# A change to a kernel

A Trainium2 kernel in raw Bass for eight cores. Each change is traced through the code before it is run; then its result is given, and at the end why.

## The inputs

From the reference program:

~~~python
kernel_name = 'mk_adj_resnorm_d1_adj_r2_348090'
_drawn_inputs = setup_inputs
def setup_inputs(seed: int=0):
    np.random.seed(seed)
    _w = jnp.asarray
    def _rec_inputs():
        import jax
        import jax.numpy as jnp
        _gk = jax.random.key(seed)
        x = -9.806e-05 + 1 * jax.random.normal(jax.random.fold_in(_gk, 1), (8192, 128), jnp.float32)
        _w = (1.0 + jnp.arange(8192, dtype=jnp.float32)) ** (-0.5)
        _w = _w / _w.mean()
        _pij = jnp.clip(0.00195312 * _w[:, None] * _w[None, :], 0.0, 1.0)
        _a = jax.random.uniform(jax.random.fold_in(_gk, 2), (8192, 8192)) < _pij
        _a = jnp.logical_or(_a, jnp.eye(8192, dtype=bool))
        _af = _a.astype(jnp.float32)
        adj = _af
        return (x, adj)
    x, adj = _rec_inputs()
    def _L0_gnn_setup():
        import jax, jax.numpy as jnp
        import numpy as np
        N, F_IN, HEADS, F_OUT = (2048, 128, 4, 32)
        DENSITY = 0.05
        key = jax.random.key(seed)
        k_x, k_adj, k_w, k_as, k_ad, k_b = jax.random.split(key, 6)
        x = jax.random.normal(k_x, (N, F_IN), dtype=jnp.float32)
        adj = (jax.random.uniform(k_adj, (N, N)) < DENSITY).astype(jnp.float32)
        adj = jnp.maximum(adj, jnp.eye(N, dtype=jnp.float32))
        weight = jax.random.normal(k_w, (HEADS * F_OUT, F_IN), dtype=jnp.float32) * 0.1
        att_src = jax.random.normal(k_as, (1, HEADS, F_OUT), dtype=jnp.float32) * 0.1
        att_dst = jax.random.normal(k_ad, (1, HEADS, F_OUT), dtype=jnp.float32) * 0.1
        bias = jax.random.normal(k_b, (HEADS * F_OUT,), dtype=jnp.float32) * 0.1
        return {'x': x, 'adj_matrix': adj, 'weight': weight, 'att_src': att_src, 'att_dst': att_dst, 'bias': bias}
    _L0_gnn_all = _L0_gnn_setup()
    _L0_gnn_in = {k: v for k, v in _L0_gnn_all.items() if k in ('weight', 'att_src', 'att_dst', 'bias')}
    del _L0_gnn_all
    return {'x': x, 'adj': adj, 'L0_gnn_weight': _L0_gnn_in['weight'], 'L0_gnn_att_src': _L0_gnn_in['att_src'], 'L0_gnn_att_dst': _L0_gnn_in['att_dst'], 'L0_gnn_bias': _L0_gnn_in['bias']}
def setup_inputs(seed=0):
    import zlib
    import numpy as np
    out = dict(_drawn_inputs(seed))
    spreads = {}
    factors = {}
    for name, (base, spread) in spreads.items():
        noise = np.random.default_rng([zlib.crc32(name.encode()), seed]).standard_normal(out[name].shape)
        drawn = base * np.exp(spread * noise) if base else spread * noise
        out[name] = jnp.asarray(drawn.astype(out[name].dtype))
    for name, factor in factors.items():
        out[name] = (out[name] * factor).astype(out[name].dtype)
    return out
~~~

## The kernel

This version passes the check below.

~~~python
from contextlib import ExitStack
import numpy as np
import concourse.bass as bass
from concourse import mybir
ALU = mybir.AluOpType
ACT = mybir.ActivationFunctionType
AX = mybir.AxisListType
F32 = mybir.dt.float32
F16 = mybir.dt.float16
BF16 = mybir.dt.bfloat16
F8 = mybir.dt.float8e4
P = 128
NCORES = 8
ADJ8 = 1.875
STEEP = 2.0 ** 30
FEATURE_SCALE = 2.0 ** 15
LEAK = 0.2
EPS = 1e-5
TPB = 4
RING = 16
ROUND = 4
CHUNK = 8
PIECE = 8
VALS = 3
EARLY_STEPS = 4
HIGH_LAG = 2
EDGES_LAG = 2
LAST_PART = 2
LAST_BY_TILE = 8
EMPTIED = {3: (0,), 4: (1,), 5: (2,), 6: (3,)}
AFTER_SUMS = (20, 26, 32)
CUT = 2.0 ** -6
GROUPS = ((0, 1), (1, 2), (2, 4), (4, 8))
PE_ORDER = "p0 s0 d0 d1 s1 d2 s2 d3 s3 s4 s5 s6 s7 t p1 b p2 p3 p4 p5 p6 p7".split()
ACT_ORDER = "S p0 d0 d1 c0 d2 c1 d3 c2 c3 E p1 e0 q p2 p3 h0 p4 h1 e1 p5 p6 e2 p7 e3 S".split()
DVE_ORDER = "l0 l1 t0 l2 l3 l4 l5 l6 l7 a c0 b c1 g c2 c3 w0 m0 m1 t1 r1 k0 w1 t2 r2 c4 c5 w2 t3 r3 c6 w3".split()
VECTOR_EARLY = 7
PREPARED = 2
FIRST_HEADS = (2, 2, 2, 2, 1, 1, 2, 2)
ACT_HEADS = ((2, 2, 2, 2, 2, 2, 2, 3), (2, 2, 3))
def gat_resnorm(nc, xT, x_own, adj, w_nat_in, w_t_in, att_src, att_dst, bias, out):
    K, N = xT.shape
    ND = x_own.shape[0]
    HEADS, FO = att_src.shape[1], att_src.shape[2]
    HF = HEADS * FO
    EXT = HF + 2 * HEADS
    NT, DT = N // P, ND // P
    IB, NB = TPB * P, DT // TPB
    NR, NCH, NPIECE = NT // ROUND, NT // CHUNK, 2 * NT // PIECE
    ALL = NB * NT
    V = FO + 1
    HALF = 2 * V
    SPAN = 2 * HALF
    PARTS = 3 * HEADS
    SUMS = PARTS * V
    BANK = 512
    PER_BANK = BANK // EXT
    NH = ND // BANK
    assert K == P and HF == P and ND == CHUNK * P and HEADS == 4 and SUMS <= BANK and 2 * TPB == 8 and IB == BANK
    assert NCH == 8 and HEADS * NT <= 256 and EXT <= 136
    assert RING == NCH * NB and NT % RING == 0 and RING % ROUND == 0
    with ExitStack() as ctx:
        def sb(name, shape, dt=F32):
            return ctx.enter_context(nc.sbuf_tensor(name, shape, dt))
        def sem(name):
            return ctx.enter_context(nc.semaphore(name))
        ps = ctx.enter_context(nc.psum_tensor("ps", [P, 8, BANK], F32))
        feat = sb("feat", [P, NT, HEADS, SPAN], F16)
        adj_f = sb("adj_f", [P, RING, IB])
        masks = sb("masks", [P, RING, IB])
        hs = sb("hs", [P, NT, EXT])
        d_rows = sb("d_rows", [P, HEADS, ND])
        val = sb("val", [P, VALS, PIECE * HF])
        s_all = sb("s_all", [P, NT, HEADS])
        wgt = sb("wgt", [P, 2, NT, HEADS])
        wgt_n = sb("wgt_n", [P, 2, NT, HEADS])
        w_s16 = sb("w_s16", [P, HEADS], BF16)
        w_abs = sb("w_abs", [P, HF + HEADS])
        x_max = sb("x_max", [P, NCH])
        size_w = sb("size_w", [P, HEADS])
        slack_w = sb("slack_w", [P, HEADS])
        ref_s = sb("ref_s", [P, HEADS])
        d_rel = sb("d_rel", [P, DT, HEADS])
        q_own = sb("q_own", [P, DT, HEADS])
        part_max = sb("part_max", [P, HEADS + 1])
        row_max = sb("row_max", [HEADS + 1, 1])
        diag_max = sb("diag_max", [HEADS + 1, HEADS + 1])
        glob = sb("glob", [P, HEADS + 1])
        head_size = sb("head_size", [P, HEADS])
        inv_size = sb("inv_size", [P, HEADS])
        ident = sb("ident", [P, P])
        ones = sb("ones", [P, P])
        head_mask = sb("head_mask", [P, HEADS])
        w_nat = sb("w_nat", [P, K])
        att = sb("att", [P, 2])
        att_cols = sb("att_cols", [P, 8])
        w_ext = sb("w_ext", [P, EXT])
        w_rep = sb("w_rep", [P, HEADS, P])
        xb = sb("xb", [P, DT, HF])
        bias_rows = sb("bias_rows", [P, HF])
        inv_den = sb("inv_den", [P, DT, HEADS])
        stats = sb("stats", [P, DT, 6])
        mean_var = sb("mean_var", [P, DT, 2])
        var_eps = sb("var_eps", [P, DT])
        rstd = sb("rstd", [P, DT])
        minus_half = sb("minus_half", [P, DT])
        x_cols = adj_f[:, :, :].rearrange("p (c r) n -> p c (r n)", c=NCH)
        x16 = adj_f[:, :, :].bitcast(BF16).rearrange("p (c r) (n k) -> p c (r n) k", c=NCH, k=2)[:, :, :, 1]
        h_of = hs[:, :, 0:HF].rearrange("p t (h f) -> p t h f", h=HEADS)
        s_of = hs[:, :, HF:HF + HEADS]
        d_of = hs[:, 0:DT, HF + HEADS:EXT]
        LATE = HEADS * V
        hs_flat = hs[:, :, :].rearrange("p t k -> p (t k)")
        part = lambda n, width: hs_flat[:, n * TPB * LATE:n * TPB * LATE + TPB * width]
        sums = part(0, SUMS).rearrange("p (t q v) -> p t q v", t=TPB, v=V)
        main = part(3, LATE).rearrange("p (t h v) -> p t h v", t=TPB, h=HEADS)
        tail = part(4, LATE).rearrange("p (t h v) -> p t h v", t=TPB, h=HEADS)
        y = part(5, 2 * HF).rearrange("p (b t k) -> p b t k", b=2, t=TPB)
        by_head = sums[:, :, 0:2 * HEADS, :].rearrange("p t (h q) v -> p t h q v", q=2)
        m_f8 = masks[:, :, :].bitcast(F8).rearrange("p r (n h) -> p r n h", h=4)
        a_f8 = adj_f[:, :, :].bitcast(F8).rearrange("p r (n h) -> p r n h", h=4)
        rough = ps[:, 7, 0:HEADS * NT]
        att_psum = ps[:, 7, 0:2 * HEADS]
        w_sums = ps[:, 6, 0:HF + HEADS]
        max_rows = ps[0:HEADS + 1, 6, 0:P]
        max_all = ps[:, 6, P:P + HEADS + 1]
        w_in = sem("w_in")
        att_in = sem("att_in")
        x_in = [sem(f"x_in{c}") for c in range(NCH)]
        own_in = sem("own_in")
        consts = sem("consts")
        w_psum = sem("w_psum")
        w_ready = sem("w_ready")
        att_ready = sem("att_ready")
        rel_ready = sem("rel_ready")
        d_rel_ready = sem("d_rel_ready")
        q_ready = sem("q_ready")
        proj_psum = sem("proj_psum")
        hs_copied = sem("hs_copied")
        d_psum = sem("d_psum")
        d_copied = sem("d_copied")
        x_maxed = sem("x_maxed")
        rough_psum = sem("rough_psum")
        s_ready = sem("s_ready")
        prep = sem("prep")
        max_psum = sem("max_psum")
        exps = sem("exps")
        wgt_ready = sem("wgt_ready")
        val_ready = sem("val_ready")
        high_done = sem("high_done")
        rest_done = sem("rest_done")
        den_done = sem("den_done")
        adj_in = [sem(f"adj_in{r}") for r in range(RING // ROUND)]
        cmp_s = sem("cmp_s")
        cmp_v = sem("cmp_v")
        masks_ready = sem("masks_ready")
        tile_used = sem("tile_used")
        sums_done = sem("sums_done")
        psum_free = sem("psum_free")
        epi = sem("epi")
        xb_ready = sem("xb_ready")
        mv_ready = sem("mv_ready")
        rstd_step = sem("rstd_step")
        norm_done = sem("norm_done")
        stored = sem("stored")
        def group_of(jt):
            return next(g for g, (first, end) in enumerate(GROUPS) if first * CHUNK <= jt < end * CHUNK)
        def act_heads(i):
            if i < len(FIRST_HEADS):
                return FIRST_HEADS[i]
            of_block = ACT_HEADS[i // NT]
            return of_block[i % len(of_block)]
        PARTS_OF = [[slice(0, TPB)]] * (NB - 1) + [[slice(t, t + LAST_PART) for t in range(0, TPB, LAST_PART)]]
        FIRST_PART = [sum(len(p) for p in PARTS_OF[:b]) for b in range(NB)]
        def emptied_after(i):
            if i < NT:
                return ()
            return EMPTIED.get(i % NT, ())
        def piece(n):
            return slice(n // 2 * PIECE, (n // 2 + 1) * PIECE), n % 2, val[:, n % VALS, :].rearrange(
                "p (t h f) -> p t h f", t=PIECE, h=HEADS)
        def columns(tiles, level, kind):
            first = kind * HALF + level * V
            return feat[:, tiles, :, first:first + FO]
        def pieces_at(i):
            if i % (PIECE // 2) or i < EARLY_STEPS:
                return ()
            n = PREPARED + (i - EARLY_STEPS) // (PIECE // 2)
            return (n,) if n < NPIECE else ()
        block = ctx.enter_context(nc.Block())
        @block.sync
        def _(sp):
            sp.dma_start(w_nat[:, :], w_nat_in).then_inc(w_in, 16)
            sp.dma_start(w_ext[:, 0:HF], w_t_in).then_inc(w_in, 16)
            for c in range(NCH):
                sp.dma_start(x_cols[:, c, :], xT[:, c * CHUNK * P:(c + 1) * CHUNK * P]).then_inc(x_in[c], 16)
            def store(b, p):
                tiles = PARTS_OF[b][p]
                first = (b * TPB + tiles.start) * P
                sp.wait_ge(norm_done, FIRST_PART[b] + p + 1)
                sp.dma_start(out[first:first + (tiles.stop - tiles.start) * P, :].rearrange("(t p) k -> p t k", p=P),
                             y[:, b % 2, tiles, :]).then_inc(stored, 16)
            for r in range(NB * NR):
                b, jt = divmod(r * ROUND, NT)
                slot = r * ROUND % RING
                if r < RING // ROUND:
                    sp.wait_ge(proj_psum, (r + 1) * ROUND * NCH // RING)
                    sp.wait_ge(x_maxed, (r + 1) * ROUND * NCH // RING)
                    sp.wait_ge(rough_psum, (r + 1) * ROUND * NCH // RING)
                    if r == 0:
                        sp.wait_ge(d_psum, HEADS * NH)
                else:
                    sp.wait_ge(tile_used, (r + 1) * ROUND - RING)
                sp.dma_start(adj_f[:, slot:slot + ROUND, :],
                             adj[jt * P:(jt + ROUND) * P, b * IB:(b + 1) * IB].rearrange("(j p) n -> p j n", p=P)
                             ).then_inc(adj_in[slot // ROUND], 16)
            for b in range(NB):
                for p in range(len(PARTS_OF[b])):
                    store(b, p)
            sp.wait_ge(stored, 16 * (FIRST_PART[NB - 1] + len(PARTS_OF[NB - 1])))
        @block.gpsimd
        def _(gp):
            gp.memset(ident[:, :], 0.0).then_inc(consts, 1)
            gp.memset(head_mask[:, :], 0.0).then_inc(consts, 1)
            gp.memset(ones[:, :], 1.0).then_inc(consts, 1)
            gp.memset(minus_half[:, :], -0.5).then_inc(consts, 1)
            gp.wait_ge(consts, 4)
            gp.affine_select(out=head_mask[:, :], in_=head_mask[:, :], compare_op=ALU.is_gt, fill=1.0,
                             base=0, pattern=[[FO, HEADS]], channel_multiplier=-1).then_inc(consts, 1)
            gp.affine_select(out=ident[:, :], in_=ident[:, :], compare_op=ALU.not_equal, fill=1.0,
                             base=0, pattern=[[-1, P]], channel_multiplier=1).then_inc(consts, 1)
            gp.wait_ge(consts, 6)
            gp.affine_select(out=head_mask[:, :], in_=head_mask[:, :], compare_op=ALU.is_gt, fill=0.0,
                             base=FO, pattern=[[FO, HEADS]], channel_multiplier=-1).then_inc(consts, 1)
            gp.wait_ge(own_in, 32)
            gp.tensor_tensor(xb[:, :, :], xb[:, :, :],
                             bias_rows[:, :].rearrange("p (a n) -> p a n", a=1).to_broadcast([P, DT, HF]),
                             ALU.add).then_inc(xb_ready, 1)
            for n in range(NPIECE):
                tiles, kind, v = piece(n)
                gp.wait_ge(high_done, n + 1)
                gp.tensor_tensor(columns(tiles, 1, kind), v, columns(tiles, 0, kind), ALU.subtract).then_inc(rest_done, 1)
            for b in range(NB):
                for p, tiles in enumerate(PARTS_OF[b]):
                    k = FIRST_PART[b] + p
                    gp.wait_ge(mv_ready, k + 1)
                    gp.tensor_scalar(var_eps[:, tiles], mean_var[:, tiles, 1], EPS, 1.0, ALU.add, ALU.mult).then_inc(rstd_step, 1)
                    gp.wait_ge(rstd_step, 2 * k + 1)
                    gp.tensor_tensor(rstd[:, tiles], var_eps[:, tiles], minus_half[:, tiles], ALU.pow).then_inc(rstd_step, 1)
        @block.tensor
        def _(pe):
            pe.wait_ge(w_in, 32)
            pe.wait_ge(att_ready, 1)
            pe.matmul(att_psum, w_nat[:, :], att_cols[:, :], start=True, stop=True).then_inc(w_psum, 1)
            pe.wait_ge(w_ready, 3)
            pe.matmul(w_sums, ones[:, :], w_abs[:, :], start=True, stop=True).then_inc(w_psum, 1)
            def rough_terms(c):
                pe.wait_ge(x_in[c], 16)
                if c == 0:
                    pe.wait_ge(w_ready, 4)
                for t in range(CHUNK):
                    place = (c * CHUNK + t) * HEADS
                    mm = pe.matmul(rough[:, place:place + HEADS], x16[:, c, t * P:(t + 1) * P], w_s16[:, :],
                                   start=True, stop=True)
                mm.then_inc(rough_psum, 1)
            def project(c):
                pe.wait_ge(x_in[c], 16)
                if c == 1:
                    pe.wait_ge(d_copied, HEADS * NH)
                if c >= 2:
                    pe.wait_ge(hs_copied, c - 1)
                for t in range(CHUNK):
                    bank, place = 3 * (c % 2) + t // PER_BANK, t % PER_BANK * EXT
                    mm = pe.matmul(ps[:, bank, place:place + EXT], x_cols[:, c, t * P:(t + 1) * P], w_ext[:, :],
                                   start=True, stop=True)
                mm.then_inc(proj_psum, 1)
            def destination_rows(h):
                for half in range(NH):
                    n = h * NH + half
                    if n >= 3:
                        pe.wait_ge(d_copied, n - 2)
                    pe.matmul(ps[:, 3 + n % 3, :], w_rep[:, h, :], x_cols[:, 0, half * BANK:(half + 1) * BANK],
                              start=True, stop=True).then_inc(d_psum, 1)
            def turn_largest(_):
                pe.wait_ge(prep, 2)
                pe.transpose(max_rows, part_max[:, :], ident[:, :]).then_inc(max_psum, 1)
            def spread_largest(_):
                pe.wait_ge(prep, 4)
                pe.matmul(max_all, ones[0:HEADS + 1, :], diag_max[:, :], start=True, stop=True).then_inc(max_psum, 1)
            for what in PE_ORDER:
                {"s": rough_terms, "p": project, "d": destination_rows, "t": turn_largest, "b": spread_largest}[what[0]](
                    int(what[1:] or 0))
            def products(b, jt, t):
                slot, nodes = jt % RING, slice(t * P, (t + 1) * P)
                first, last = jt == 0, jt == NT - 1
                for h in range(3):
                    pe.matmul(ps[:, 2 * t, h * SPAN:(h + 1) * SPAN], m_f8[:, slot, nodes, h], feat[:, jt, h, :],
                              start=first and h == 0, stop=last and h == 2, skip_group_check=True)
                pe.matmul(ps[:, 2 * t + 1, 0:SPAN], m_f8[:, slot, nodes, 3], feat[:, jt, 3, :],
                          start=first, stop=False, skip_group_check=True)
                mm = pe.matmul(ps[:, 2 * t + 1, SPAN:SPAN + HEADS * HALF], a_f8[:, slot, nodes, 3],
                               feat[:, jt, :, HALF:SPAN], start=False, stop=last, skip_group_check=True)
                if last:
                    mm.then_inc(sums_done, 1)
                elif t == TPB - 1:
                    mm.then_inc(tile_used, 1)
            def tile_ready(b, jt):
                if jt % ROUND == 0:
                    pe.wait_ge(masks_ready, b * NR + jt // ROUND + 1)
                if b == 0 and jt % PIECE == 0:
                    pe.wait_ge(rest_done, 2 * (jt // PIECE) + 2)
                    for g, (first, _) in enumerate(GROUPS):
                        if jt == first * CHUNK:
                            pe.wait_ge(den_done, 2 * (g + 1))
            pe.wait_ge(hs_copied, NCH)
            pe.wait_ge(prep, 5)
            for b in range(NB):
                by_tile = LAST_BY_TILE if b == NB - 1 else ROUND
                for t in range(TPB):
                    if b > 0:
                        pe.wait_ge(psum_free, (b - 1) * TPB + t + 1)
                    for jt in range(ROUND):
                        if t == 0:
                            tile_ready(b, jt)
                        products(b, jt, t)
                    if b > 0 and t == 0:
                        pe.wait_ge(sums_done, b * TPB)
                        pe.sem_inc(tile_used, 1)
                for jt in range(ROUND, NT - by_tile):
                    tile_ready(b, jt)
                    for t in range(TPB):
                        products(b, jt, t)
                for t in range(TPB):
                    for jt in range(NT - by_tile, NT):
                        if t == 0:
                            tile_ready(b, jt)
                        products(b, jt, t)
        @block.scalar
        def _(act):
            with nc.allow_non_contiguous_dma(reason="two columns of 128 values"):
                act.dma_start(att[:, 0:1], att_src.rearrange("a h (f o) -> (a h f) o", o=1)).then_inc(att_in, 16)
                act.dma_start(att[:, 1:2], att_dst.rearrange("a h (f o) -> (a h f) o", o=1)).then_inc(att_in, 16)
            def compare(i):
                b, jt = divmod(i, NT)
                if i >= RING:
                    act.wait_ge(tile_used, i - RING + 1)
                if b == 0:
                    act.wait_ge(s_ready, group_of(jt) + 1)
                if i < CHUNK:
                    act.wait_ge(d_copied, act_heads(i) * NH)
                if i == CHUNK:
                    act.wait_ge(d_copied, HEADS * NH)
                for h in range(act_heads(i)):
                    op = act.activation(m_f8[:, i % RING, :, h], d_rows[:, h, b * IB:(b + 1) * IB], ACT.Sigmoid,
                                        bias=s_all[:, jt, h:h + 1], saturate=False)
                op.then_inc(cmp_s, 1)
            def high(n):
                tiles, kind, v = piece(n)
                act.wait_ge(val_ready, n + 1)
                act.activation(columns(tiles, 0, kind), v, ACT.Copy).then_inc(high_done, 1)
            def copy_projected(c):
                act.wait_ge(proj_psum, c + 1)
                for b, first in enumerate(range(0, CHUNK, PER_BANK)):
                    n = min(PER_BANK, CHUNK - first)
                    op = act.activation(hs[:, c * CHUNK + first:c * CHUNK + first + n, :],
                                        ps[:, 3 * (c % 2) + b, 0:n * EXT].rearrange("p (t k) -> p t k", t=n), ACT.Copy)
                op.then_inc(hs_copied, 1)
            def copy_row(h):
                for half in range(NH):
                    n = h * NH + half
                    act.wait_ge(d_psum, n + 1)
                    act.activation(d_rows[:, h, half * BANK:(half + 1) * BANK], ps[:, 3 + n % 3, :],
                                   ACT.Copy).then_inc(d_copied, 1)
            def exponentials(g):
                tiles = slice(GROUPS[g][0] * CHUNK, GROUPS[g][1] * CHUNK)
                act.wait_ge(rel_ready, g + 1)
                act.activation(wgt[:, 0, tiles, :], s_of[:, tiles, :], ACT.Exp, scale=1.0 / STEEP)
                act.activation(wgt[:, 1, tiles, :], s_of[:, tiles, :], ACT.Exp, scale=LEAK / STEEP).then_inc(exps, 1)
            def own_exponentials(_):
                act.wait_ge(d_rel_ready, 1)
                act.activation(q_own[:, :, :], d_rel[:, :, :], ACT.Exp, scale=(1.0 - LEAK) / STEEP).then_inc(q_ready, 1)
            act.dma_start(xb[:, :, :], x_own.rearrange("(t p) k -> p t k", p=P)).then_inc(own_in, 16)
            act.dma_start(bias_rows[:, :], bias.rearrange("(a n) -> a n", a=1).to_broadcast([P, HF])).then_inc(own_in, 16)
            def load_table(func):
                return lambda _: act.preload_act_table(func)
            for what in ACT_ORDER:
                {"S": load_table(ACT.Sigmoid), "E": load_table(ACT.Exp), "p": copy_projected, "d": copy_row,
                 "e": exponentials, "q": own_exponentials, "h": high, "c": compare}[what[0]](int(what[1:] or 0))
            for i in range(EARLY_STEPS, ALL):
                compare(i)
                for n in pieces_at(i - HIGH_LAG):
                    high(n)
        @block.vector
        def _(dve):
            dve.wait_ge(att_in, 32)
            dve.wait_ge(consts, 7)
            dve.tensor_scalar(att_cols[:, 0:HEADS], head_mask[:, :], att[:, 0:1], STEEP, ALU.mult, ALU.mult)
            dve.tensor_scalar(att_cols[:, HEADS:8], head_mask[:, :], att[:, 1:2], STEEP, ALU.mult, ALU.mult).then_inc(att_ready, 1)
            dve.wait_ge(w_psum, 1)
            dve.wait_ge(w_in, 32)
            dve.tensor_copy(w_ext[:, HF:EXT], att_psum).then_inc(w_ready, 1)
            dve.tensor_copy(w_s16[:, :], att_psum[:, 0:HEADS]).then_inc(w_ready, 1)
            dve.wait_ge(w_ready, 1)
            dve.tensor_reduce(w_abs[:, :], w_ext[:, 0:HF + HEADS].rearrange("p (k o) -> p k o", o=1), AX.X, ALU.max,
                              apply_absolute_value=True).then_inc(w_ready, 1)
            dve.tensor_copy(w_rep[:, :, :], att_psum[:, HEADS:8].rearrange("p (h o) -> p h o", o=1)
                            .to_broadcast([P, HEADS, P])).then_inc(w_ready, 1)
            dve.wait_ge(w_psum, 2)
            dve.tensor_reduce(size_w[:, :], w_sums[:, 0:HF].rearrange("p (h f) -> p h f", h=HEADS), AX.X, ALU.max)
            dve.tensor_scalar(slack_w[:, :], w_sums[:, HF:HF + HEADS], CUT, None, ALU.mult).then_inc(w_ready, 1)
            def compare(i):
                b, jt = divmod(i, NT)
                if i >= RING:
                    dve.wait_ge(tile_used, i - RING + 1)
                if b == 0:
                    dve.wait_ge(s_ready, group_of(jt) + 1)
                if i == 0:
                    dve.wait_ge(d_copied, HEADS * NH)
                for h in range(act_heads(i), HEADS):
                    op = dve.tensor_scalar(m_f8[:, i % RING, :, h], d_rows[:, h, b * IB:(b + 1) * IB],
                                           s_all[:, jt, h:h + 1], 0.0, ALU.add, ALU.is_gt, saturate=False)
                op.then_inc(cmp_v, 1)
            def keep_edges(r):
                first = r * ROUND
                slots = slice(first % RING, first % RING + ROUND)
                dve.wait_ge(cmp_v, first + ROUND)
                dve.wait_ge(cmp_s, first + ROUND)
                dve.wait_ge(adj_in[first % RING // ROUND], 16 * (first // RING + 1))
                dve.tensor_tensor(masks[:, slots, :], masks[:, slots, :], adj_f[:, slots, :], ALU.min).then_inc(masks_ready, 1)
            def multiply(n):
                tiles, kind, v = piece(n)
                if n >= VALS:
                    dve.wait_ge(rest_done, n - VALS + 1)
                dve.tensor_tensor(v, h_of[:, tiles, :, :],
                                  wgt_n[:, kind, tiles, :].rearrange("p t (h o) -> p t h o", o=1)
                                  .to_broadcast([P, PIECE, HEADS, FO]), ALU.mult).then_inc(val_ready, 1)
            def terms(g):
                tiles = slice(GROUPS[g][0] * CHUNK, GROUPS[g][1] * CHUNK)
                dve.wait_ge(hs_copied, GROUPS[g][1])
                dve.tensor_copy(s_all[:, tiles, :], s_of[:, tiles, :]).then_inc(s_ready, 1)
            def relative(g):
                n = (GROUPS[g][1] - GROUPS[g][0]) * CHUNK
                tiles = slice(GROUPS[g][0] * CHUNK, GROUPS[g][1] * CHUNK)
                dve.wait_ge(s_ready, g + 1)
                dve.tensor_tensor(s_of[:, tiles, :], s_all[:, tiles, :],
                                  ref_s[:, :].rearrange("p (a h) -> p a h", a=1).to_broadcast([P, n, HEADS]),
                                  ALU.subtract).then_inc(rel_ready, 1)
            def weights(g):
                n = (GROUPS[g][1] - GROUPS[g][0]) * CHUNK
                tiles = slice(GROUPS[g][0] * CHUNK, GROUPS[g][1] * CHUNK)
                last = feat[:, tiles, :, :].rearrange("p t h (k c) -> p k t h c", k=2)
                dve.wait_ge(exps, g + 1)
                for kind in range(2):
                    op = dve.scalar_tensor_tensor(out=wgt_n[:, kind, tiles, :], in0=wgt[:, kind, tiles, :],
                                                  scalar=FEATURE_SCALE,
                                                  in1=inv_size[:, :].rearrange("p (a h) -> p a h", a=1)
                                                  .to_broadcast([P, n, HEADS]), op0=ALU.mult, op1=ALU.mult)
                op.then_inc(wgt_ready, 1)
                for kind in range(2):
                    op = dve.tensor_scalar(last[:, kind, :, :, FO], wgt[:, kind, tiles, :], FEATURE_SCALE, None, ALU.mult)
                op.then_inc(den_done, 1)
                dve.wait_ge(den_done, 2 * g + 1)
                for kind in range(2):
                    op = dve.scalar_tensor_tensor(out=last[:, kind, :, :, V + FO], in0=wgt[:, kind, tiles, :],
                                                  scalar=FEATURE_SCALE, in1=last[:, kind, :, :, FO],
                                                  op0=ALU.mult, op1=ALU.subtract)
                op.then_inc(den_done, 1)
                dve.wait_ge(wgt_ready, g + 1)
            def largest(c):
                dve.wait_ge(x_in[c], 16)
                dve.tensor_reduce(x_max[:, c:c + 1], x_cols[:, c, :], AX.X, ALU.max,
                                  apply_absolute_value=True).then_inc(x_maxed, 1)
            def maxima(_):
                dve.wait_ge(rough_psum, NCH)
                dve.tensor_reduce(part_max[:, 0:HEADS], rough.rearrange("p (t h) -> p h t", h=HEADS), AX.X,
                                  ALU.max).then_inc(prep, 1)
                dve.wait_ge(x_maxed, NCH)
                dve.tensor_reduce(part_max[:, HEADS:HEADS + 1], x_max[:, :], AX.X, ALU.max).then_inc(prep, 1)
            def maxima_of_all(_):
                dve.wait_ge(max_psum, 1)
                dve.tensor_reduce(row_max[:, :], max_rows, AX.X, ALU.max).then_inc(prep, 1)
                dve.wait_ge(prep, 3)
                dve.tensor_scalar(diag_max[:, :], ident[0:HEADS + 1, 0:HEADS + 1], row_max[:, 0:1], None,
                                  ALU.mult).then_inc(prep, 1)
            def references(_):
                dve.wait_ge(max_psum, 2)
                dve.tensor_copy(glob[:, :], max_all).then_inc(prep, 1)
                dve.wait_ge(prep, 5)
                dve.wait_ge(w_ready, 5)
                dve.scalar_tensor_tensor(out=ref_s[:, :], in0=slack_w[:, :], scalar=glob[:, HEADS:HEADS + 1],
                                         in1=glob[:, 0:HEADS], op0=ALU.mult, op1=ALU.add).then_inc(prep, 1)
                dve.tensor_scalar(head_size[:, :], size_w[:, :], glob[:, HEADS:HEADS + 1], 1e-30, ALU.mult,
                                  ALU.max).then_inc(prep, 1)
                dve.wait_ge(prep, 7)
                relative(0)
                dve.reciprocal(inv_size[:, :], head_size[:, :]).then_inc(prep, 1)
                dve.tensor_tensor(d_rel[:, :, :], d_of, ref_s[:, :].rearrange("p (a h) -> p a h", a=1)
                                  .to_broadcast([P, DT, HEADS]), ALU.add).then_inc(d_rel_ready, 1)
                dve.wait_ge(prep, 8)
            for what in DVE_ORDER:
                {"t": terms, "r": relative, "w": weights, "m": multiply, "c": compare, "k": keep_edges,
                 "l": largest, "a": maxima, "b": maxima_of_all, "g": references}[what[0]](int(what[1:] or 0))
            def take_sums(b, t):
                dve.wait_ge(sums_done, b * TPB + t + 1)
                for bank in range(2):
                    q = slice(PARTS // 2 * bank, PARTS // 2 * (bank + 1))
                    op = dve.tensor_reduce(sums[:, t, q, :],
                                           ps[:, 2 * t + bank, 0:SUMS].rearrange("p (q l v) -> p q v l", l=2, v=V),
                                           AX.X, ALU.add)
                op.then_inc(psum_free, 1)
            EPI = 8
            def attention(b, p):
                tiles, k = PARTS_OF[b][p], FIRST_PART[b] + p
                n = tiles.stop - tiles.start
                dve.wait_ge(psum_free, b * TPB + tiles.stop)
                if k == 0:
                    dve.wait_ge(q_ready, 1)
                for t in range(tiles.start, tiles.stop):
                    op = dve.scalar_tensor_tensor(out=tail[:, t, :, :], in0=sums[:, t, 2 * HEADS:PARTS, :],
                                                  scalar=1.0 / ADJ8, in1=by_head[:, t, :, 1, :],
                                                  op0=ALU.mult, op1=ALU.subtract)
                op.then_inc(epi, 1)
                for t in range(tiles.start, tiles.stop):
                    op = dve.tensor_tensor(main[:, t, :, :], by_head[:, t, :, 0, :],
                                           q_own[:, b * TPB + t, :].rearrange("p (h o) -> p h o", o=1)
                                           .to_broadcast([P, HEADS, V]), ALU.mult)
                op.then_inc(epi, 1)
                dve.wait_ge(epi, k * EPI + 2)
                dve.tensor_tensor(main[:, tiles, :, :], main[:, tiles, :, :], tail[:, tiles, :, :],
                                  ALU.add).then_inc(epi, 1)
                dve.wait_ge(epi, k * EPI + 3)
                dve.reciprocal(inv_den[:, tiles, :], main[:, tiles, :, FO]).then_inc(epi, 1)
                dve.wait_ge(epi, k * EPI + 4)
                dve.tensor_tensor(inv_den[:, tiles, :], inv_den[:, tiles, :],
                                  head_size[:, :].rearrange("p (a h) -> p a h", a=1).to_broadcast([P, n, HEADS]),
                                  ALU.mult).then_inc(epi, 1)
                dve.wait_ge(epi, k * EPI + 5)
                dve.tensor_tensor(y[:, b % 2, tiles, :].rearrange("p t (h f) -> p t h f", h=HEADS),
                                  main[:, tiles, :, 0:FO],
                                  inv_den[:, tiles, :].rearrange("p t (h o) -> p t h o", o=1)
                                  .to_broadcast([P, n, HEADS, FO]), ALU.mult).then_inc(epi, 1)
            def residual_stats(b, p):
                tiles, k = PARTS_OF[b][p], FIRST_PART[b] + p
                if k == 0:
                    dve.wait_ge(xb_ready, 1)
                dve.wait_ge(epi, k * EPI + 6)
                own = slice(b * TPB + tiles.start, b * TPB + tiles.stop)
                dve.tensor_tensor(y[:, b % 2, tiles, :], y[:, b % 2, tiles, :], xb[:, own, :], ALU.add).then_inc(epi, 1)
                dve.wait_ge(epi, k * EPI + 7)
                for t in range(tiles.start, tiles.stop):
                    op = dve.bn_stats(stats[:, t, :], y[:, b % 2, t, :])
                op.then_inc(epi, 1)
                dve.wait_ge(epi, k * EPI + 8)
                if b > 0 and p == 0:
                    dve.wait_ge(rstd_step, 2 * k)
                for t in range(tiles.start, tiles.stop):
                    op = dve.bn_aggr(mean_var[:, t, :], stats[:, t, :])
                op.then_inc(mv_ready, 1)
            def normalise(b, p):
                tiles, k = PARTS_OF[b][p], FIRST_PART[b] + p
                dve.wait_ge(rstd_step, 2 * k + 2)
                for t in range(tiles.start, tiles.stop):
                    op = dve.tensor_scalar(y[:, b % 2, t, :], y[:, b % 2, t, :], mean_var[:, t, 0:1], rstd[:, t:t + 1],
                                           ALU.subtract, ALU.mult)
                op.then_inc(norm_done, 1)
            for i in range(EARLY_STEPS, ALL):
                if i >= VECTOR_EARLY:
                    compare(i)
                if i % ROUND == EDGES_LAG - 1 and i >= EARLY_STEPS + ROUND:
                    keep_edges(i // ROUND - 1)
                for n in pieces_at(i):
                    multiply(n)
                for t in emptied_after(i):
                    take_sums(i // NT - 1, t)
                if i // NT > 0:
                    if i % NT == AFTER_SUMS[0]:
                        attention(i // NT - 1, 0)
                    if i % NT == AFTER_SUMS[1]:
                        residual_stats(i // NT - 1, 0)
                    if i % NT == AFTER_SUMS[2]:
                        normalise(i // NT - 1, 0)
            keep_edges(NB * NR - 1)
            b, parts = NB - 1, PARTS_OF[NB - 1]
            for p, tiles in enumerate(parts):
                for t in range(tiles.start, tiles.stop):
                    take_sums(b, t)
                attention(b, p)
                residual_stats(b, p)
            for p in range(len(parts)):
                normalise(b, p)
def kernel(x, adj, L0_gnn_weight, L0_gnn_att_src, L0_gnn_att_dst, L0_gnn_bias):
    import concourse.bacc as bacc
    from concourse.bass_utils import run_bass_kernel_spmd
    x, adj, weight = np.asarray(x), np.asarray(adj), np.asarray(L0_gnn_weight)
    rows = x.shape[0] // NCORES
    shared = {"in_w_nat": weight, "in_w_t": np.ascontiguousarray(weight.T), "in_att_src": np.asarray(L0_gnn_att_src),
              "in_att_dst": np.asarray(L0_gnn_att_dst), "in_bias": np.asarray(L0_gnn_bias)}
    in_maps = []
    for core in range(NCORES):
        own = slice(core * rows, (core + 1) * rows)
        x_c = np.roll(x, -core * rows, axis=0)
        in_maps.append({"in_xT": np.ascontiguousarray(x_c.T), "in_x_own": np.ascontiguousarray(x[own]),
                        "in_adj": np.roll(np.ascontiguousarray(adj[:, own]), -core * rows, axis=0), **shared})
    nc = bacc.Bacc("TRN2", target_bir_lowering=False, num_devices=NCORES)
    names = ["xT", "x_own", "adj", "w_nat", "w_t", "att_src", "att_dst", "bias"]
    args = [nc.dram_tensor("in_" + n, in_maps[0]["in_" + n].shape, mybir.dt.from_np(in_maps[0]["in_" + n].dtype), kind="ExternalInput").ap()
            for n in names]
    out = nc.dram_tensor("out_rows", (rows, x.shape[1]), F32, kind="ExternalOutput").ap()
    gat_resnorm(nc, *args, out)
    r = run_bass_kernel_spmd(nc, in_maps, core_ids=list(range(NCORES)))
    return np.concatenate([r.results[core]["out_rows"] for core in range(NCORES)], axis=0)
~~~

## The check

Each version is built for the chip and then run in the instruction-level simulator with its race detector on. The run must end, and the outputs must be finite and agree with the reference within bounds. A version can fail by a data race, a semaphore race, a deadlock, NaN or inf, wrong values, a read of memory that it has not written, or a refusal by the build. The simulator fills memory that was never written with NaN and refuses most reads of bytes that still belong to an earlier tile.

## Change 1, to the kernel above

~~~diff
--- before.py
+++ after.py
@@ -236,10 +236,19 @@
             gp.tensor_tensor(xb[:, :, :], xb[:, :, :],
                              bias_rows[:, :].rearrange("p (a n) -> p a n", a=1).to_broadcast([P, DT, HF]),
                              ALU.add).then_inc(xb_ready, 1)
+            def multiply(n):
+                tiles, kind, v = piece(n)
+                gp.wait_ge(wgt_ready, group_of(tiles.start) + 1)
+                gp.wait_ge(rest_done, n - VALS + 1)
+                gp.tensor_tensor(v, h_of[:, tiles, :, :],
+                                 wgt_n[:, kind, tiles, :].rearrange("p t (h o) -> p t h o", o=1)
+                                 .to_broadcast([P, PIECE, HEADS, FO]), ALU.mult).then_inc(val_ready, 1)
             for n in range(NPIECE):
                 tiles, kind, v = piece(n)
                 gp.wait_ge(high_done, n + 1)
                 gp.tensor_tensor(columns(tiles, 1, kind), v, columns(tiles, 0, kind), ALU.subtract).then_inc(rest_done, 1)
+                if VALS <= n + 2 < NPIECE:
+                    multiply(n + 2)
             for b in range(NB):
                 for p, tiles in enumerate(PARTS_OF[b]):
                     k = FIRST_PART[b] + p
@@ -429,8 +438,6 @@
                 dve.tensor_tensor(masks[:, slots, :], masks[:, slots, :], adj_f[:, slots, :], ALU.min).then_inc(masks_ready, 1)
             def multiply(n):
                 tiles, kind, v = piece(n)
-                if n >= VALS:
-                    dve.wait_ge(rest_done, n - VALS + 1)
                 dve.tensor_tensor(v, h_of[:, tiles, :, :],
                                   wgt_n[:, kind, tiles, :].rearrange("p t (h o) -> p t h o", o=1)
                                   .to_broadcast([P, PIECE, HEADS, FO]), ALU.mult).then_inc(val_ready, 1)
@@ -569,7 +576,8 @@
                 if i % ROUND == EDGES_LAG - 1 and i >= EARLY_STEPS + ROUND:
                     keep_edges(i // ROUND - 1)
                 for n in pieces_at(i):
-                    multiply(n)
+                    if n < VALS:
+                        multiply(n)
                 for t in emptied_after(i):
                     take_sums(i // NT - 1, t)
                 if i // NT > 0:
~~~

### Trace

**Step 1. The hunks.**
- Hunk 1 adds a `multiply(n)` to the gpsimd stream. It waits on `wgt_ready` and `rest_done`, reads `hs` and `wgt_n`, writes `val[:, n % 3]` and increments `val_ready`. It is called as `multiply(n + 2)` after each subtraction when `VALS <= n + 2 < NPIECE`.
- Hunk 2 removes the `rest_done` wait from the vector `multiply`.
- Hunk 3 limits the vector loop's `multiply(n)` to `n < VALS`.

**Step 2. Sizes and coverage.** N = 8192 gives NT = 64, DT = 8, NB = 2, NPIECE = 2·64/8 = 16. In gpsimd, n = 0 gives 2, which fails `VALS <= n + 2`. Then n = 1 gives piece 3, n = 7 gives 9, n = 13 gives 15, and n = 14 gives 16, which is refused. On the vector engine, `m0` and `m1` of `DVE_ORDER` make pieces 0 and 1, and `pieces_at(4)` makes n = 2. Each piece is produced once, for sixteen increments of `val_ready`. The count is complete.

**Step 3. Operands.** The new gpsimd operation takes two float32 SBUF inputs and a float32 SBUF output of shape [128, 8, 4, 32], the weights being broadcast. No PSUM is touched, which is the access the Trainium skill's GPSIMD page forbids. The names `h_of`, `wgt_n`, `piece`, `group_of` and `val_ready` all exist in the enclosing scope. Legal.

**Step 4. Are `wgt_n` and `hs` ready for gpsimd?** Piece 3 covers tiles 8 to 15, kind 1. `group_of(8)` is 1, so the wait is `wgt_ready >= 2`. `weights(1)` increments it on the second `scalar_tensor_tensor`, after both kinds are issued on the vector FIFO. `weights(g)` follows `terms(g)`, which waited for `hs_copied`, so the features are ordered too. Piece 9 covers tiles 32 to 39, group 3, and waits for 4. Piece 15 covers 56 to 63, also group 3. These reads are covered.

**Step 5. Is the slot free when gpsimd writes?** Piece 3 writes slot 0. The wait is `rest_done >= 1`, set by the subtraction of piece 0, and that subtraction had waited `high_done >= 1`, so the scalar reader of slot 0 is finished too. Piece 9 also writes slot 0 and waits for 7, the subtraction of piece 6. Piece 15 waits for 13, the subtraction of piece 12. The semaphore wait also covers the Q7 cores, which program order alone does not. Slot reuse closes.

**Step 6. Does the removed vector wait matter?** The vector engine now makes only pieces 0, 1 and 2, in slots 0, 1 and 2, each for the first time. The old guard `if n >= VALS` was never true for these. Nothing is lost for the slots.

**Step 7. Who increments `val_ready`, and in what order?** The semaphore now has two producers. The consumer is `act.wait_ge(val_ready, n + 1)`, which treats the value as the number of pieces finished in index order.
- Values 1 and 2: gpsimd's first increment follows its subtraction 1, which waits `high_done >= 2`, and that follows `val_ready >= 2`. Only pieces 0 and 1 can have counted. Safe.
- Value 3: is vector piece 2 ordered before gpsimd piece 3? The gpsimd path needs `high_done >= 2`, `wgt_ready >= 2` and `rest_done >= 1`. In `DVE_ORDER`, `w1` raises `wgt_ready` to 2, and then `t2 r2 c4 c5 w2 t3 r3 c6 w3` follow. Only after these does the loop at i = 4 reach `multiply(2)`. None of the three gpsimd waits refers to piece 2.
- Reverse direction: does vector `multiply(2)` wait for anything from gpsimd? Its `rest_done` wait does not exist for n = 2, and none of the intervening `DVE_ORDER` items waits for gpsimd work after subtraction 1.

The two increments are unordered in both directions.

**Step 8. The schedule by hand.** The scalar order has `h0 p4 h1 e1 p5 p6 e2 p7 e3 S`. After `h1`, `high_done` is 2. gpsimd subtracts piece 1. `e1` lets the vector engine run `w1`, `wgt_ready` becomes 2, and gpsimd starts piece 3. Piece 3 is 1024 elements per partition, a few microseconds at the gpsimd two-input rate. Meanwhile the vector engine still has `c4`, `c5`, `w2`, `c6` and `w3`, the last needing `exps >= 4` after `p7`. So piece 3 very likely takes `val_ready` from 2 to 3 while piece 2 is not written.

The scalar engine meets `high(2)` at i = 6, through `pieces_at(6 - 2)`. Its wait is `val_ready >= 3`, which either increment meets. If gpsimd's meets it, `val` slot 2 may be read before the vector write. That is also a possible data race or a read of unwritten memory, depending on how late `multiply(2)` is against `compare(4)` to `compare(6)`.

**Step 9. Do later values suffer?** `high(3)` waits for 4, which needs both pieces 2 and 3, since piece 4 follows subtraction 2 and hence `high(2)`. From there on all increments come from gpsimd in order. The fault is confined to value 3.

**Step 10. Deadlock and later reuse.** gpsimd subtraction 2 needs `high_done >= 3`, and vector piece 2 waits for nothing, so that progresses. High of piece 15 runs at i = 58, whose compare needs `tile_used >= 43`. Those tiles lie below 56 and do not need pieces 14 and 15. No cycle. The epilogue reuse of `hs` follows `sums_done`, which follows `rest_done >= 16`, so all gpsimd multiplies are finished.

**Step 11. Weighing.** Slots, weights, legality and progress close. The ambiguity of `val_ready >= 3` is present on every schedule: the vector increment for piece 2 and the gpsimd increment for piece 3 can each meet it. The unordered read of slot 2 is its consequence and a near alternative report. The forecast is a semaphore race on `val_ready`, with a data race on `val` second.

Verdict before the run: it fails with a semaphore race (chance of passing: 4 in 100).

### Result

The version failed with a data race.

~~~text
RaceCondition: Single-core race (core 0)
WRITE(val) without proper synchronization with prior op READ(val) which is Activation instruction #60, but this WRITE is only synchronized with Activation instructions through #55.
Prior Instruction I-3132 : ACT Activation wait:S[val_ready]>=3 out=[dt.float16@feat_set+4224:[[33792, 128], [132, 32], [1, 32]]] in=[dt.float32@val_set+2048:[[3072, 128], [1, 1024]], 0, 1, 0] func=ActivationFunctionType.Copy  update:S[high_done]++1
Current Instruction I-3732 : DVE TensorTensor wait:S[wgt_ready]>=4 out=[dt.float32@val_set+2048:[[3072, 128], [1, 1024]]] in=[dt.float32@hs_set+1088:[[8704, 128], [136, 8], [1, 128]], dt.float32@wgt_n_set+32:[[512, 128], [1, 32], [0, 32]]] op=AluOpType.mult  update:S[val_ready]++1
~~~

## Trying a fix

Steps 7 and 8 found this: I-3132 is `high(2)`, waiting `val_ready` >= 3 at `val` offset 2048, slot 2, and I-3732 is vector `multiply(2)`. Piece 3 must wait for pieces 0 to 2, so the Pool `multiply` needs `val_ready >= n` before it counts.

~~~diff
--- before.py
+++ after.py
@@ -240,4 +240,5 @@
                 tiles, kind, v = piece(n)
                 gp.wait_ge(wgt_ready, group_of(tiles.start) + 1)
+                gp.wait_ge(val_ready, n)
                 gp.wait_ge(rest_done, n - VALS + 1)
                 gp.tensor_tensor(v, h_of[:, tiles, :, :],
~~~

With the wait, piece 3 counts only after vector piece 2, so value 3 means pieces 0 to 2, and every later count follows the one before it. The new risk is a cycle: vector piece 2 waits for nothing from gpsimd, and later waits name gpsimd's own earlier pieces, so none is seen. Slot reuse and the `hs` epilogue stay ordered by `rest_done`. A hidden ordering of the new gpsimd reads remains a small risk. Chance of passing: 92 in 100.

The patched version passed the check.

The run confirms that the wait closes the race on slot 2 and that nothing deadlocks; the patched version was not run on a chip. It is a cure, with more order than needed: only piece 3 needs it. From piece 4 on it waits for gpsimd's own `multiply(n - 1)`, which gives up any start of the Q7 cores before that completes. The split stays, and the code shows no other place to mend.

## Why change 1 failed

A wait for a count of `n + 1` means "pieces 0 to n are finished" only if the increment of every later piece is ordered after that wait, or after the increments of pieces 0 to n. The rule comes from the code: `act.wait_ge(val_ready, n + 1)` names a number and not a producer. The Trainium skill's overview says that engines synchronise only through semaphores, so a chip could also copy unwritten bytes into `feat`. Before the change the vector engine was the sole producer, in index order.

The trace in hindsight. Steps 7 and 8 found the exact mechanism, including the slot and the wait value. Step 11 ranked "a semaphore race on `val_ready`" above the data race. The unordered increments are a real semaphore race, but the step assumed, without checking, that they would be reported before the access they fail to protect. The message reports that access instead.

Step 9 is false, and the hole reaches step 5: its "Slot reuse closes", which step 11 repeats for the slots, is false for slot 2. It says that `val_ready >= 4` needs piece 2 because piece 4 follows `high(2)`, but `high(2)` can pass on the increment of piece 3. Pieces 0, 1, 3 and 4 can then make the count 4. `high(3)` still finds piece 3 written, but the fault is not confined to value 3: gpsimd's subtraction 2 reads slot 2 and its `multiply(5)` rewrites it, and neither is ordered after the vector write of piece 2. The patched version orders both, since piece 3 and all that follows it come after piece 2.

The `compare(4)` to `compare(6)` of step 8 are the scalar engine's. With `VECTOR_EARLY = 7` the vector loop does no compare at i = 4, so `multiply(2)` comes directly after `w3`, which waits for `e3`. The scalar engine goes from `e3` through the table load and three compares to `high(2)`.

To carry over. When work on a rotating buffer is split between two engines that increment one counting semaphore, check at the handover that the second producer's first increment is ordered after the first one's last increment, or after the consumer's wait that counts it. Where it is ordered after neither, name the buffer access left unordered, since here that access was what the checker reported.
